# Modulated transformer block with attention, shared expert and routed mixture of experts

A Trainium2 kernel in raw Bass, and a series of changes to it. Each change is traced through the code, then its result is given.

The kernel runs five stages in turn: modulation rows, QKV projection, attention, output projection with routing and a shared expert, and routed experts. Each stage gives every engine its own instruction stream in a Block and orders the streams with counted semaphores, to whose wait values `Sem.wait` adds a fixed credit. In the projections and the experts' up and down products, float32 operands are split into a high and a low F32R part, and three matmuls per product restore most of the precision. In `stage_experts`, body(e, r, i) is software-pipelined: it transposes the gathered rows of expert e + 2, runs the up projection of expert e + 1 and the down projection of expert e. A one-hot matrix of batch indices is transposed into ps_o, copied to onehotT[q] and multiplied with the gate rows to give each slot its gate.

## The inputs

The reference program's inputs, by name, type and shape:

~~~text
L0_attn_x: float32 [8, 1024, 512]
L0_attn_w_q: float32 [512, 512]
L0_attn_b_q: float32 [512]
L0_attn_w_k: float32 [512, 512]
L0_attn_b_k: float32 [512]
L0_attn_w_v: float32 [512, 512]
L0_attn_b_v: float32 [512]
L0_attn_w_o: float32 [512, 512]
L0_attn_b_o: float32 [512]
L0_ffn_gate_w: float32 [32, 512]
L0_ffn_bias_corr: float32 [32]
L0_ffn_up_w: float32 [32, 256, 512]
L0_ffn_down_w: float32 [32, 512, 256]
L0_ffn_shared_up_w: float32 [1024, 512]
L0_ffn_shared_down_w: float32 [512, 1024]
L0_c: float32 [8, 512]
L0_wmod: float32 [512, 3072]
~~~

## The kernel

This version passes the check below. Parts that the changes do not touch are left out, as marked.

~~~python
import numpy as np
import concourse.bass as bass
from concourse import mybir
from contextlib import ExitStack
FP32 = mybir.dt.float32
F32R = mybir.dt.float32r
BF16 = mybir.dt.bfloat16
I32 = mybir.dt.int32
U32 = mybir.dt.uint32
ALU = mybir.AluOpType
ACT = mybir.ActivationFunctionType
AX = mybir.AxisListType
P = 128
NB, S, D = 8, 1024, 512
T = NB * S
DK = D // P
HD = 32
NG = D // P
GH = P // HD
UNIT = 512
UT = UNIT // P
HALVES = S // UNIT
NE, NGR, EPG = 32, 8, 4
TOPG, TOPK = 4, 4
HID, HS, CAP = 256, 1024, 256
ROUTE_SCALE = 2.5
EPS = 1e-5
MASKED = -1.0e30
QHI, QLO, KHI, KLO = range(4)
SLOTS = NE * CAP
M_SA, M_CA, M_GA, M_SB, M_CB, M_GB = range(6)
def raw(ap):
    return ap.bitcast(FP32)
class Chain:
    def __init__(self, eng, sem, base):
        self.eng, self.sem, self.base, self.n = eng, sem, base, 0
# ... lines 37 to 39 left out
    def wait(self):
        self.sem.wait(self.eng, self.base + self.n)
class Sem:
    def __init__(self, sem, credit):
        self.sem, self.credit = sem, credit
    def wait(self, eng, value):
        low = value if isinstance(value, int) else value.min_val
        if isinstance(value, int) and value <= 0:
            return
        assert isinstance(value, int) or low + self.credit > 0, (self.sem, low)
        eng.wait_ge(self.sem, value + self.credit)
def hold(eng, sem, value, mark):
    sem.wait(eng, value)
    eng.sem_inc(mark.sem, 1)
class Scope:
    def __init__(self, nc, ctx, prefix, credit=16):
        self.nc, self.ctx, self.prefix, self.credit, self.all = nc, ctx, prefix, credit, []
    def sb(self, name, shape, dt):
        return self.ctx.enter_context(self.nc.sbuf_tensor(self.prefix + name, shape, dt))
    def ps(self, name, shape=(P, 512), dt=FP32):
        return self.ctx.enter_context(self.nc.psum_tensor(self.prefix + name, list(shape), dt))
    def sem(self, name, credit=None):
        sem = Sem(self.ctx.enter_context(self.nc.semaphore(self.prefix + name)),
                  self.credit if credit is None else credit)
        self.all.append(sem)
        return sem
    def sems(self, name, n, credit=None):
        return [self.sem(f"{name}{i}", credit) for i in range(n)]
# ... lines 68 to 71 left out
STAT_LINKS, ROOT_LINKS = 2, 5
# ... lines 73 to 94 left out
def stage_modulation(nc, cT, wmod, mod_dram, h2_dram, info_dram, out):
    with ExitStack() as ctx:
# ... lines 97 to 105 left out
        SP_TILES = SLOTS // P
# ... lines 107 to 115 left out
        def _(sp):
            sp.dma_start(c_sb[:, :, :], cT.rearrange("(k p) b -> p k b", p=P)).then_inc(loaded.sem, 16)
            sp.dma_start(w_sb[:, :, :], wmod.rearrange("(k p) n -> p k n", p=P)).then_inc(loaded.sem, 16)
            info_done.wait(sp, 1)
            for r in range(CAP // P):
                sp.dma_start(h2_dram[T + r * P:T + (r + 1) * P, :], zero[:, :]).then_inc(stored.sem, 16)
                sp.dma_start(out[T + r * P:T + (r + 1) * P, :], zero[:, :]).then_inc(stored.sem, 16)
            sp.dma_start(info_dram.rearrange("(n p) c -> p n c", p=P), info[:, :, :]).then_inc(stored.sem, 16)
            sp.dma_start(mod_dram[NB:NB + 1, :, :].rearrange("b j d -> (b j) d"), zero[0:6, :]).then_inc(stored.sem, 16)
            ready.wait(sp, 1)
            sp.dma_start(mod_dram[0:NB, :, :], res[:, :, :]).then_inc(stored.sem, 16)
            stored.wait(sp, 16 * (2 * CAP // P + 3))
        @block.gpsimd
        def _(pool):
            pool.memset(zero[:, :], 0.0)
            pool.memset(info[:, :, :], 0.0)
            pool.iota(pad_i[:, :], pattern=[[0, NE], [P, CAP // P]], base=T, channel_multiplier=1).then_inc(pool_own.sem, 1)
            pool_own.wait(pool, 1)
            pool.tensor_copy(info[:, :, 0], pad_i[:, :]).then_inc(info_done.sem, 1)
        @block.scalar
        def _(act):
            loaded.wait(act, 32)
            act.activation(sig[:, :, :], c_sb[:, :, :], ACT.Sigmoid).then_inc(sig_done.sem, 1)
        @block.tensor
        def _(pe):
            silu_done.wait(pe, 1)
            for j in range(6):
                for k in range(DK):
                    last = pe.matmul(ps[j][:, :], silu[:, k, :], w_sb[:, k, j * D:(j + 1) * D],
                                     start=k == 0, stop=k == DK - 1)
                last.then_inc(mm.sem, 1)
        @block.vector
        def _(dve):
            chain = Chain(dve, own, 0)
            sig_done.wait(dve, 1)
            dve.tensor_tensor(silu[:, :, :], c_sb[:, :, :], sig[:, :, :], ALU.mult).then_inc(silu_done.sem, 1)
            for j in range(6):
                mm.wait(dve, j + 1)
                if j in (M_CA, M_CB):
                    last = dve.tensor_scalar_add(res[:, j, :], ps[j][:, :], 1.0)
                else:
                    last = dve.tensor_copy(res[:, j, :], ps[j][:, :])
            chain.done(last)
            chain.wait()
            for n, j in enumerate(gates):
                dve.tensor_scalar(sign[:, n, :], res[:, j, :], 0.0, 2.0, ALU.is_ge, ALU.mult)
                last = dve.tensor_scalar(mag[:, n, :], res[:, j, :], -1.0, 0.25, ALU.mult, ALU.max)
            chain.done(last)
            chain.wait()
            for n, j in enumerate(gates):
                last = dve.tensor_tensor(mag[:, n, :], mag[:, n, :], res[:, j, :], ALU.max)
            chain.done(last)
            chain.wait()
            for n, j in enumerate(gates):
                last = dve.scalar_tensor_tensor(res[:, j, :], sign[:, n, :], -1.0, mag[:, n, :],
                                                op0=ALU.add, op1=ALU.mult)
            last.then_inc(ready.sem, 1)
# ... lines 173 to 178 left out
def stage_qkv(nc, x, wqkvT, bqk, bv, mod_dram, qk_dram, v_dram):
    with ExitStack() as ctx:
# ... lines 181 to 196 left out
        RING, BANKS = 4, 6
# ... lines 198 to 210 left out
        NQK = 2 * NG
        NM = NQK + UT
        block = ctx.enter_context(nc.Block())
        LAST = NB - 1
        def steps(eng, body):
            with eng.Fori(0, LAST) as b:
                for half in range(HALVES):
                    body(b, half, True)
            for half in range(HALVES):
                body(LAST, half, half + 1 < HALVES)
# ... lines 221 to 266 left out
        def _(pool):
            make_identity(pool, ident, pool_own, 0)
            def modulate(u, half, b):
                mod_in.wait(pool, 32 * (b + 1))
                for t in range(UT):
                    norm_done.wait(pool, UT * u + t + 1)
                    xt = x_sb[half][:, t, :]
                    pool.tensor_tensor(xt, xt, mod[:, 1, :], ALU.mult).then_inc(mul_done.sem, 1)
                    mul_done.wait(pool, UT * u + t + 1)
                    pool.tensor_tensor(xt, xt, mod[:, 0, :], ALU.add).then_inc(h_done.sem, 1)
            modulate(0, 0, 0)
            def body(b, half, more):
                if more:
                    u = b * HALVES + half
                    modulate(u + 1, 1 - half, b + half)
            steps(pool, body)
        @block.scalar
        def _(act):
            for j in range(3):
                w_loaded.wait(act, 16 * (j + 1))
                act.activation(w_hi[j][:, :, :], wraw[:, :, :], ACT.Copy).then_inc(w_hi_done.sem, 1)
            consts.wait(act, 32)
            def root(u):
                var_done.wait(act, u + 1)
                act.activation(std[:, :], mv[:, :, 1], ACT.Sqrt).then_inc(std_done.sem, 1)
            root(0)
            def body(b, half, more):
                u = b * HALVES + half
                mm_done.wait(act, NM * (u - 1))
                for k in range(DK):
                    tr_done.wait(act, DK * u + k + 1)
                    act.activation(hT_hi[half][:, k, :], ps_t[k % 2][:, :], ACT.Copy).then_inc(hi_done.sem, 1)
                if more:
                    root(u + 1)
                for n in range(NQK):
                    mm_done.wait(act, NM * u + n + 1)
                    use = (NQK // RING) * u + n // RING
                    qk_out[n % RING].wait(act, 32 * use)
                    act.activation(out_hi[n % RING][:, :], ps_m[n % BANKS][:, :], ACT.Identity,
                                   bias=bqk_sb[:, n:n + 1]).then_inc(ehi_done.sem, 1)
            steps(act, body)
        @block.vector
        def _(dve):
# ... lines 310 to 313 left out
            LINKS = 1 + STAT_LINKS + ROOT_LINKS
# ... lines 315 to 381 left out
def stage_attention(nc, qk_dram, v_dram, o_dram):
    STACK = 3 * HD
    ROWS = STACK + 2
    KT = S // P
    QH = S // UNIT
    GROUPS = NB * NG
    SLOT = 3
    NPT = 2 * GH
    with ExitStack() as ctx:
# ... lines 391 to 421 left out
        HT = UNIT // P
        chunks = [(qh, kt) for qh in range(QH) for kt in
                  [0] + list(range(qh * HT + 1, (qh + 1) * HT)) + ([qh * HT] if qh else []) + list(range(1, qh * HT))]
        ENDS = [c for c in range(len(chunks)) if c + 1 == len(chunks) or chunks[c + 1][0] != chunks[c][0]]
        N1, NC = len(order1), len(chunks)
        NP = NC * GH
        TILES = [2, 3, 4, 4, 2, 3, 4, 4, 3, 3, 0, 0]
        TURN = NC - 2
# ... lines 430 to 440 left out
        def steps(step):
            LOOPS = (GROUPS - 3) // SLOT - 1
            def run(eng):
                first = Group(0, 0, 0)
                step(first, None)
                step(first.ahead(1), first)
                with eng.Fori(0, LOOPS) as i:
                    for j in range(SLOT):
                        prev = Group(i * SLOT, 0, i).ahead(j + 1)
                        step(prev.ahead(1), prev)
                for g in range(LOOPS * SLOT + 1, GROUPS):
                    prev = first.ahead(g)
                    step(prev.ahead(1) if g + 1 < GROUPS else None, prev)
            return run
# ... lines 455 to 497 left out
        def _(pool):
# ... lines 499 to 508 left out
            for i in range(SLOT):
                pool_own.wait(pool, n + 5 + i)
                pool.memset(raw(ks[i][STACK:ROWS, :, :]), 1.0).then_inc(pool_own.sem, 1)
            pool_own.wait(pool, n + 5 + SLOT)
            pool.sem_inc(consts.sem, 1)
            LINKS = 3
# ... lines 515 to 536 left out
        def _(act):
            act.preload_act_table_set("natural_log_exp_and_others")
            def take(group, qh, c):
                pv_done.wait(act, NC * group.g + c + 1)
                olo_done.wait(act, QH * group.g + qh - 1)
                act.activation(total_sb[qh][:, :], ps_sum[:, :], ACT.Copy).then_inc(t_free.sem, 1)
            def invert(group, qh, c):
                n = QH * group.g + qh + 1
# ... lines 545 to 572 left out
        def _(dve):
            def take(group, qh, c):
                pv_done.wait(dve, NC * group.g + c + 1)
                olo_done.wait(dve, QH * group.g + qh - 1)
                dve.tensor_copy(o32[qh][:, :], ps_o[:, :]).then_inc(o_free.sem, 1)
            def step(cur, prev):
                def maxima(lo, hi):
# ... lines 580 to 609 left out
        def _(pe):
            consts.wait(pe, 1)
            def step(cur, prev):
# ... lines 613 to 642 left out
                def turn():
                    max_done.wait(pe, N1 * (cur.g + 1))
                    pe.transpose(ps_s[0][0:GH * KT, 0:P], rowmax[:, :], ident[:, :]).then_inc(mt_done.sem, 1)
                if cur:
                    q_in[cur.slot].wait(pe, 96 * (cur.use + 1))
# ... lines 648 to 672 left out
                            weigh(group, (c - 1) % NC)
                        if group and h == 2:
                            total(group, (c - 1) % NC)
                if not cur:
                    weigh(prev, NC - 1)
                    total(prev, NC - 1)
            steps(step)(pe)
def stage_project_route_shared(nc, x, o_dram, mod_dram, woT, bo, gateT, bias, upT, downT, h2_dram, info_dram, out):
    UP = HS // P
    RING = 4
    with ExitStack() as ctx:
        s = Scope(nc, ctx, "ffn_")
        wo_hi, wo_lo = s.sb("wo_hi", [P, DK, D], F32R), s.sb("wo_lo", [P, DK, D], F32R)
        up_hi, up_lo = s.sb("up_hi", [P, DK, HS], F32R), s.sb("up_lo", [P, DK, HS], F32R)
        dn_hi, dn_lo = s.sb("dn_hi", [P, UP, D], F32R), s.sb("dn_lo", [P, UP, D], F32R)
        gt_hi, gt_lo = s.sb("gt_hi", [P, DK, NE], F32R), s.sb("gt_lo", [P, DK, NE], F32R)
        o_hi, o_lo = s.sb("o_hi", [P, NG, UNIT], F32R), s.sb("o_lo", [P, NG, UNIT], F32R)
        x_sb = [s.sb(f"x{p}", [P, UT, D], FP32) for p in range(2)]
        h2 = s.sb("h2", [P, UT, D], FP32)
        hT_hi, hT_lo = s.sb("hT_hi", [P, DK, UNIT], F32R), s.sb("hT_lo", [P, DK, UNIT], F32R)
        a_hi, a_lo = s.sb("a_hi", [P, UP, UNIT], F32R), s.sb("a_lo", [P, UP, UNIT], F32R)
        relu = [s.sb(f"relu{i}", [P, UNIT], FP32) for i in range(2)]
        att = s.sb("att", [P, D], FP32)
        mod = s.sb("mod", [P, 3, D], FP32)
        gb = s.sb("gb", [P, D], FP32)
        bo_sb = s.sb("bo", [P, D], FP32)
        bias_sb = s.sb("bias", [P, NE], FP32)
        ident = s.sb("ident", [P, P], FP32)
        before = s.sb("before", [P, P], BF16)
        ones = s.sb("ones", [P, P], BF16)
        stats, tmp = s.sb("stats", [P, UT, 6], FP32), s.sb("tmp", [P, UT, 3], FP32)
        mv, std, rstd = s.sb("mv", [P, UT, 2], FP32), s.sb("std", [P, UT], FP32), s.sb("rstd", [P, UT], FP32)
        UG = UT * NGR
# ... lines 706 to 717 left out
        sel, sel_acc = s.sb("sel", [P, UT, NE], BF16), s.sb("sel_acc", [P, NE], BF16)
        sel_sum = s.sb("sel_sum", [P, NE], FP32)
        place, over = s.sb("place", [P, UT, TOPK], FP32), s.sb("over", [P, UT, TOPK], FP32)
        tok_i, tok = s.sb("tok_i", [P, UT], I32), s.sb("tok", [P, UT], FP32)
        slot = [s.sb(f"slot{p}", [P, UT * TOPK], I32) for p in range(2)]
        info = [s.sb(f"info{p}", [P, UT * TOPK, 2], FP32) for p in range(2)]
        ps_t = [s.ps(f"ps_t{n}") for n in range(2)]
        ps_m = [s.ps(f"ps_m{n}") for n in range(RING)]
        ps_g, ps_pos = s.ps("ps_g"), s.ps("ps_pos")
        wraw = (h2, x_sb[1])
        w_in, w_hi_done, w_lo_done = s.sems("w_in", 2), s.sem("w_hi"), s.sem("w_lo")
        consts, pool_own, iotas, mark = s.sem("consts"), s.sem("pool_own"), s.sem("iotas"), s.sem("mark")
        o_in, x_in, mod_in, gb_in = s.sem("o_in"), s.sems("x_in", 2), s.sem("mod_in"), s.sem("gb_in")
        dve_own, var_done, std_done, norm_done = s.sem("dve_own"), s.sem("var"), s.sem("std"), s.sem("norm")
        mul_done, h_done = s.sem("mul"), s.sem("h")
        tr_done, hi_done, lo_done = s.sem("tr"), s.sem("hi"), s.sem("lo")
        gate_done, score_done, sel_done, pos_done = s.sem("gate"), s.sem("score"), s.sem("sel"), s.sem("pos")
        up_done, relu_done = s.sem("up"), s.sem("relu")
        sq_done, ahi_done, alo_done = s.sem("sq"), s.sem("ahi"), s.sem("alo")
        proj_done, att_done = s.sem("proj"), s.sem("att")
# ... lines 738 to 741 left out
        LAST = NB - 1
        def steps(eng, body):
            with eng.Fori(0, LAST) as b:
                for half in range(HALVES):
                    body(b, half, True)
            for half in range(HALVES):
                body(LAST, half, half + 1 < HALVES)
# ... lines 749 to 753 left out
        NW = len(pieces)
# ... lines 755 to 758 left out
        def _(sp):
            s.give_credit(sp)
            def load_o(b, half):
                for part, tile in ((0, o_hi), (1, o_lo)):
                    src = o_dram[part, bass.ds(b * NG, NG), :, half * UNIT:(half + 1) * UNIT]
                    sp.dma_start(raw(tile[:, :, :]), src.rearrange("g p t -> p g t")).then_inc(o_in.sem, 16)
            def load_x(b, half):
                src = x[bass.ds(b, 1), half * UNIT:(half + 1) * UNIT, :]
                sp.dma_start(x_sb[half][:, :, :], src.rearrange("o (t p) d -> p (o t) d", p=P)).then_inc(x_in[half].sem, 16)
            def load_mod(b):
                for m, j in enumerate((M_GA, M_CB, M_SB)):
# ... lines 770 to 772 left out
            def store_h2(b, half):
                u = b * HALVES + half
                h_done.wait(sp, UT * (u + 1))
                dst = h2_dram[bass.ds(u * UNIT, UNIT), :]
                sp.dma_start(dst.rearrange("(t p) d -> p t d", p=P), h2[:, :, :]).then_inc(h2_out.sem, 16)
            load_o(0, 0)
            load_x(0, 0)
# ... lines 780 to 783 left out
            for n in range(NW):
                if n >= 2:
                    w_lo_done.wait(sp, n - 1)
                sp.dma_start(raw_piece(n), pieces[n][0]).then_inc(w_in[n % 2].sem, 16)
            w_lo_done.wait(sp, NW)
            load_x(0, 1)
            proj_done.wait(sp, UT)
            load_o(0, 1)
            store_h2(0, 0)
            def body(b, half, more):
# ... lines 794 to 807 left out
                dst = out[bass.ds(u * UNIT, UNIT), :]
                sp.dma_start(dst.rearrange("(t p) d -> p t d", p=P), x_sb[half][:, :, :]).then_inc(x_out[half].sem, 16)
                if not (isinstance(b, int) and b == LAST):
                    x_out[half].wait(sp, 16 * (b + 1))
# ... lines 812 to 851 left out
        def _(act):
            for n in range(NW):
                w_in[n % 2].wait(act, 16 * (n // 2 + 1))
                act.activation(pieces[n][1], raw_piece(n), ACT.Copy).then_inc(w_hi_done.sem, 1)
            def root(u):
                var_done.wait(act, u + 1)
                act.activation(std[:, :], mv[:, :, 1], ACT.Sqrt).then_inc(std_done.sem, 1)
            root(0)
            def body(b, half, more):
                u = b * HALVES + half
                up_done.wait(act, UP * u)
                for k in range(DK):
                    tr_done.wait(act, DK * u + k + 1)
                    act.activation(hT_hi[:, k, :], ps_t[k % 2][:, :], ACT.Copy).then_inc(hi_done.sem, 1)
                down_done.wait(act, UT * u)
                def high(n):
                    sq_done.wait(act, UP * u + n + 1)
                    act.activation(a_hi[:, n, :], relu[n % 2][:, :], ACT.Copy).then_inc(ahi_done.sem, 1)
                for n in range(UP):
                    up_done.wait(act, UP * u + n + 1)
                    alo_done.wait(act, UP * u + n - 1)
                    act.activation(relu[n % 2][:, :], ps_m[n % RING][:, :], ACT.Relu).then_inc(relu_done.sem, 1)
                    if n:
                        high(n - 1)
                high(UP - 1)
                if more:
                    root(u + 1)
                gate_done.wait(act, u + 1)
                act.activation(score[:, :, :].rearrange("p t e -> p (t e)"), ps_g[:, 0:UT * NE], ACT.Sigmoid).then_inc(score_done.sem, 1)
            steps(act, body)
        @block.vector
        def _(dve):
# ... lines 884 to 889 left out
            for n in range(NW):
                w_hi_done.wait(dve, n + 1)
                dve.tensor_tensor(pieces[n][2], raw_piece(n), raw(pieces[n][1]), ALU.subtract).then_inc(w_lo_done.sem, 1)
            consts.wait(dve, 32)
            LINKS = 2 * UT + 1 + STAT_LINKS + ROOT_LINKS
            def attend(b, half):
# ... lines 896 to 900 left out
                for t in range(UT):
                    proj_done.wait(dve, UT * u + t + 1)
                    dve.tensor_tensor(att[:, :], ps_m[t % RING][:, :], bo_sb[:, :], ALU.add).then_inc(att_done.sem, 1)
                    att_done.wait(dve, UT * u + t + 1)
                    chain.done(dve.tensor_tensor(att[:, :], att[:, :], mod[:, 0, :], ALU.mult))
# ... lines 906 to 915 left out
                assert chain.n == LINKS
                tr_done.wait(dve, DK * u)
                h2_out.wait(dve, 16 * u)
                for t in range(UT):
                    dve.tensor_scalar(h2[:, t, :], xs[:, t, :], mv[:, t, 0:1], rstd[:, t:t + 1],
                                      ALU.subtract, ALU.mult).then_inc(norm_done.sem, 1)
            def groups(t):
                return t.rearrange("p (t g) -> p t g", t=UT)
            def choose(u):
# ... lines 925 to 927 left out
                pairs = biased[:, :, :].rearrange("p t (g r) -> p (t g) r", r=EPG)
                dve.tensor_tensor(pair_hi[:, :, :], pairs[:, :, 0::2], pairs[:, :, 1::2], ALU.max)
                dve.tensor_tensor(pair_lo[:, :, :], pairs[:, :, 0::2], pairs[:, :, 1::2], ALU.min)
                dve.drain()
                best, second, third = (grp[:, i, :] for i in range(3))
                dve.tensor_tensor(best, pair_hi[:, :, 0], pair_hi[:, :, 1], ALU.max)
                dve.tensor_tensor(second, pair_hi[:, :, 0], pair_hi[:, :, 1], ALU.min)
                dve.tensor_tensor(third, pair_lo[:, :, 0], pair_lo[:, :, 1], ALU.max)
                dve.drain()
                dve.tensor_tensor(second, second, third, ALU.max)
                dve.drain()
                dve.tensor_tensor(best, best, second, ALU.add)
                dve.drain()
                other = groups(best).unsqueeze(2).broadcast_to([P, UT, NGR, NGR])
                own = groups(best).unsqueeze(3).broadcast_to([P, UT, NGR, NGR])
                four = lambda t: t[:, :, :].rearrange("p (t g) h -> p t g h", t=UT)
                dve.tensor_tensor(four(ahead), other, own, ALU.is_gt)
                dve.tensor_tensor(four(ties), other, own, ALU.is_equal)
                dve.drain()
                dve.tensor_tensor(four(ties), four(ties), earlier[:, :, :].unsqueeze(1).broadcast_to([P, UT, NGR, NGR]), ALU.mult)
                dve.drain()
                dve.tensor_tensor(ahead[:, :, :], ahead[:, :, :], ties[:, :, :], ALU.add)
                dve.drain()
                dve.tensor_reduce(grp[:, 2, :], ahead[:, :, :], axis=AX.X, op=ALU.add)
                dve.memset(masked[:, :, :], 0.0)
                dve.drain()
                dve.tensor_single_scalar(chosen[:, :], grp[:, 2, :], float(TOPG), op=ALU.is_lt)
                dve.drain()
                dve.copy_predicated(masked[:, :, :].rearrange("p t (g r) -> p (t g) r", r=EPG),
                                    chosen[:, :].unsqueeze(2).broadcast_to([P, UG, EPG]), pairs)
                dve.drain()
                for t in range(UT):
                    dve.max(top[:, t, :], masked[:, t, :])
                dve.drain()
                for t in range(UT):
                    dve.max_index(top_idx[:, t, :], top[:, t, :], masked[:, t, :])
                dve.drain()
                dve.tensor_copy(expert[:, :, :], top_idx[:, :, 0:TOPK])
# ... lines 966 to 971 left out
                with nc.allow_low_precision("0 or 1"):
                    dve.tensor_reduce(sel[:, :, :], onehot[:, :, :, :].rearrange("p t k e -> p t e k"), axis=AX.X, op=ALU.add).then_inc(sel_done.sem, 1)
                dve.tensor_tensor(picked[:, :, :, :], onehot[:, :, :, :], score[:, :, :].unsqueeze(2).broadcast_to([P, UT, TOPK, NE]), ALU.mult)
                dve.drain()
# ... lines 976 to 1003 left out
            def body(b, half, more):
                u = b * HALVES + half
                for k in range(DK):
                    hi_done.wait(dve, DK * u + k + 1)
                    dve.tensor_tensor(hT_lo[:, k, :], ps_t[k % 2][:, :], raw(hT_hi[:, k, :]), ALU.subtract).then_inc(lo_done.sem, 1)
                def low(n):
                    ahi_done.wait(dve, UP * u + n + 1)
                    dve.tensor_tensor(a_lo[:, n, :], relu[n % 2][:, :], raw(a_hi[:, n, :]), ALU.subtract).then_inc(alo_done.sem, 1)
                for n in range(UP):
                    relu_done.wait(dve, UP * u + n + 1)
                    dve.tensor_tensor(relu[n % 2][:, :], relu[n % 2][:, :], relu[n % 2][:, :], ALU.mult).then_inc(sq_done.sem, 1)
                    if n:
                        low(n - 1)
# ... lines 1017 to 1021 left out
                for t in range(UT):
                    down_done.wait(dve, UT * u + t + 1)
                    if t:
                        out_done.wait(dve, UT * u + t)
                    dve.tensor_tensor(att[:, :], ps_m[t % RING][:, :], gb[:, :], ALU.mult).then_inc(fin_done.sem, 1)
                    fin_done.wait(dve, UT * u + t + 1)
                    dve.tensor_tensor(x_sb[half][:, t, :], x_sb[half][:, t, :], att[:, :], ALU.add).then_inc(out_done.sem, 1)
                give_slots(u, b, half)
            steps(dve, body)
        @block.tensor
        def _(pe):
            THREE = ((0, 0), (0, 1), (1, 0))
# ... lines 1034 to 1046 left out
            pool_own.wait(pe, 5)
            w_lo_done.wait(pe, 1)
            project(0, 0, lambda t: None)
            w_lo_done.wait(pe, NW)
            def body(b, half, more):
                u = b * HALVES + half
                h_done.wait(pe, UT * (u + 1))
                for k in range(DK):
                    lo_done.wait(pe, DK * u + k - 1)
                    for t in range(UT):
                        last = pe.transpose(ps_t[k % 2][:, t * P:(t + 1) * P], h2[:, t, k * P:(k + 1) * P], ident[:, :])
                    last.then_inc(tr_done.sem, 1)
                lo_done.wait(pe, DK * (u + 1))
                score_done.wait(pe, u)
                for t in range(UT):
                    cols = slice(t * P, (t + 1) * P)
                    last = exact(ps_g[:, t * NE:(t + 1) * NE], [((hT_hi[:, k, cols], hT_lo[:, k, cols]), (gt_hi[:, k, :], gt_lo[:, k, :]))
                                                               for k in range(DK)])
                last.then_inc(gate_done.sem, 1)
                for n in range(UP):
                    if n < RING:
                        fin_done.wait(pe, UT * (u - 1) + n + 1)
                    else:
                        relu_done.wait(pe, UP * u + n - RING + 1)
                    cols = slice(n * P, (n + 1) * P)
                    exact(ps_m[n % RING][:, :], [((up_hi[:, k, cols], up_lo[:, k, cols]), (hT_hi[:, k, :], hT_lo[:, k, :]))
                                                 for k in range(DK)]).then_inc(up_done.sem, 1)
                if more:
                    project(*((b, 1) if half == 0 else (b + 1, 0)), lambda t: relu_done.wait(pe, UP * u + UP - RING + t + 1))
                alo_done.wait(pe, UP * (u + 1))
                for t in range(UT):
                    if more:
                        att_done.wait(pe, UT * (u + 1) + t + 1)
                    else:
                        relu_done.wait(pe, UP * (u + 1))
                    cols = slice(t * P, (t + 1) * P)
                    exact(ps_m[t % RING][:, :], [((a_hi[:, n, cols], a_lo[:, n, cols]), (dn_hi[:, n, :], dn_lo[:, n, :]))
                                                 for n in range(UP)]).then_inc(down_done.sem, 1)
                sel_done.wait(pe, u + 1)
                slot_done.wait(pe, u)
# ... lines 1087 to 1094 left out
def stage_experts(nc, e_upT, e_downT, h2_dram, mod_dram, info_dram, out):
    J, HT = CAP // P, HID // P
    AHEAD, R = 2, 4
    NK = NB + 1
    with ExitStack() as ctx:
# ... lines 1100 to 1120 left out
        a_hi, a_lo = ([s.sb(f"{n}{p}", [P, HT, CAP], F32R) for p in two] for n in ("a_hi", "a_lo"))
        y = [s.sb(f"y{p}", [P, J, D], FP32) for p in two]
        ident = s.sb("ident", [P, P], FP32)
        ps_t = [s.ps(f"ps_t{n}") for n in range(2)]
        ps_u, ps_o = s.ps("ps_u"), s.ps("ps_o", (NK, CAP))
        ps_y, ps_g = ([s.ps(f"{n}{j}") for j in range(J)] for n in ("ps_y", "ps_g"))
        w_in = s.sems("w_in", 2)
        consts, pool_own, iota_done = s.sem("consts"), s.sem("pool_own"), s.sem("iota")
        x_in, added = s.sems("x_in", R, credit=0), s.sem("added", credit=0)
        mark, dve_mark, added_seen = s.sem("mark"), s.sem("dve_mark"), s.sem("added_seen")
        slots_done, gb_hi_done, gb_done = s.sem("slots"), s.sem("gb_hi"), s.sem("gb")
        get_done, aux_done = s.sem("get"), s.sem("aux")
        uphi_done, dnhi_done, uplo_done, dnlo_done = s.sem("uphi"), s.sem("dnhi"), s.sem("uplo"), s.sem("dnlo")
        tr_done, xhi_done, xlo_done = s.sem("tr"), s.sem("xhi"), s.sem("xlo")
        up_done, relu_done, sq_done = s.sem("up"), s.sem("relu"), s.sem("sq")
        ahi_done, alo_done = s.sem("ahi"), s.sem("alo")
        ot_done, oht_done, gate_done = s.sem("ot"), s.sem("oht"), s.sem("gate")
        y_mm, g_mm, y_done = s.sem("y_mm"), s.sem("g_mm"), s.sem("y")
        block = ctx.enter_context(nc.Block())
        def live(e):
            return not isinstance(e, int) or 0 <= e < NE
        def steps(eng, body):
            for e in range(-AHEAD, 0):
                body(e, R + e, -1)
            with eng.Fori(0, NE // R - 1) as i:
                for r in ring:
                    body(i * R + r, r, i)
            for r in ring:
                body(NE - R + r, r, NE // R - 1)
        @block.sync
        def _(sp):
            s.give_credit(sp)
            sp.dma_start(info[:, :, :], info_dram.rearrange("(n p) c -> p n c", p=P)).then_inc(consts.sem, 16)
            sp.dma_start(gb[:, :], mod_dram[:, M_GB, :]).then_inc(consts.sem, 16)
            def load(e, p):
                uplo_done.wait(sp, e - 1)
                dnlo_done.wait(sp, e - 1)
                sp.dma_start(upr[p][:, :, :], e_upT[bass.ds(e, 1), :, :].rearrange("o (k p) n -> p (o k) n", p=P)).then_inc(w_in[p].sem, 16)
                sp.dma_start(dnr[p][:, :, :], e_downT[bass.ds(e, 1), :, :].rearrange("o (k p) n -> p (o k) n", p=P)).then_inc(w_in[p].sem, 16)
            for e in two:
                load(e, e)
            with sp.Fori(1, NE // 2) as i:
                for p in two:
                    load(i * 2 + p, p)
# ... lines 1165 to 1194 left out
        def _(act):
            consts.wait(act, 32)
            act.activation(gb_hi[:, :], gb[:, :], ACT.Copy).then_inc(gb_hi_done.sem, 1)
            def body(e, r, i):
                half = i * (R // 2)
                if live(e + 2):
                    w_in[r % 2].wait(act, 32 * (half + (r + 2) // 2 + 1))
                    up_done.wait(act, e + 1)
                    act.activation(up_hi[r % 2][:, :, :], upr[r % 2][:, :, :], ACT.Copy).then_inc(uphi_done.sem, 1)
                if live(e + 1):
                    q = (r + 1) % 2
                    y_mm.wait(act, J * e)
                    act.activation(dn_hi[q][:, :, :], dnr[q][:, :, :], ACT.Copy).then_inc(dnhi_done.sem, 1)
                if live(e + 2):
                    for n in range(2):
                        tr_done.wait(act, 2 * (e + 2) + n + 1)
                        act.activation(xT_hi[r % 2][:, 2 * n:2 * n + 2, :].rearrange("p k c -> p (k c)"), ps_t[n][:, :], ACT.Copy).then_inc(xhi_done.sem, 1)
                if live(e + 1):
                    up_done.wait(act, e + 2)
                    alo_done.wait(act, e + 1)
                    act.activation(relu[:, :, :].rearrange("p n c -> p (n c)"), ps_u[:, :], ACT.Relu).then_inc(relu_done.sem, 1)
                    sq_done.wait(act, e + 2)
                    act.activation(a_hi[q][:, :, :], relu[:, :, :], ACT.Copy).then_inc(ahi_done.sem, 1)
                if live(e):
                    y_done.wait(act, J * e)
                    for j in range(J):
                        g_mm.wait(act, J * e + j + 1)
                        act.activation(gate[:, j, :], ps_g[j][:, :], ACT.Copy).then_inc(gate_done.sem, 1)
                if live(e + 1):
                    ot_done.wait(act, e + 2)
                    act.activation(onehotT[q][:, :], ps_o[:, :], ACT.Copy).then_inc(oht_done.sem, 1)
            steps(act, body)
        @block.vector
        def _(dve):
            consts.wait(dve, 32)
            dve.tensor_copy(tok_all[:, :], info[:, :, 0])
            iota_done.wait(dve, 1)
            dve.tensor_copy(iota[:, :], iota_i[:, :])
            dve.drain()
            dve.tensor_single_scalar(batch_i[:, :], tok_all[:, :], S.bit_length() - 1, op=ALU.logical_shift_right)
            for r in ring:
                dve.tensor_copy(tok_get[r][:, :], tok_all[:, r * J:(r + 1) * J]).then_inc(get_done.sem, 1)
            dve.drain()
            dve.tensor_copy(batch[:, :], batch_i[:, :]).then_inc(slots_done.sem, 1)
            gb_hi_done.wait(dve, 1)
            dve.tensor_tensor(gb_lo[:, :], gb[:, :], raw(gb_hi[:, :]), ALU.subtract).then_inc(gb_done.sem, 1)
            slots_done.wait(dve, 1)
            def body(e, r, i):
                if live(e + 1):
                    n, q = (r + 1) % R, (r + 1) % 2
                    cols = bass.ds((e + 1) * J, J)
                    hold(dve, added_seen, e - 3, dve_mark)
                    dve.tensor_copy(tok_add[n][:, :], tok_all[:, cols])
                    dve.tensor_copy(weight[n][:, :], info[:, cols, 1])
                    ot_done.wait(dve, e + 1)
                    dve.tensor_tensor(onehot[:, :, :], batch[:, cols].unsqueeze(2).broadcast_to([P, J, NK]),
                                      iota[:, :].unsqueeze(1).broadcast_to([P, J, NK]), ALU.is_equal).then_inc(aux_done.sem, 1)
                if live(e) and live(e + R):
                    hold(dve, tr_done, 2 * (e + 1), dve_mark)
                    dve.tensor_copy(tok_get[r][:, :], tok_all[:, bass.ds((e + R) * J, J)]).then_inc(get_done.sem, 1)
                if live(e + 2):
                    uphi_done.wait(dve, e + 3)
                    dve.tensor_tensor(up_lo[r % 2][:, :, :], upr[r % 2][:, :, :], raw(up_hi[r % 2][:, :, :]), ALU.subtract).then_inc(uplo_done.sem, 1)
                if live(e + 1):
                    dnhi_done.wait(dve, e + 2)
                    dve.tensor_tensor(dn_lo[q][:, :, :], dnr[q][:, :, :], raw(dn_hi[q][:, :, :]), ALU.subtract).then_inc(dnlo_done.sem, 1)
                if live(e + 2):
                    for n in range(2):
                        xhi_done.wait(dve, 2 * (e + 2) + n + 1)
                        dve.tensor_tensor(xT_lo[r % 2][:, 2 * n:2 * n + 2, :].rearrange("p k c -> p (k c)"), ps_t[n][:, :],
                                          raw(xT_hi[r % 2][:, 2 * n:2 * n + 2, :]).rearrange("p k c -> p (k c)"), ALU.subtract).then_inc(xlo_done.sem, 1)
                if live(e + 1):
                    relu_done.wait(dve, e + 2)
                    dve.tensor_tensor(relu[:, :, :], relu[:, :, :], relu[:, :, :], ALU.mult).then_inc(sq_done.sem, 1)
                    ahi_done.wait(dve, e + 2)
                    dve.tensor_tensor(a_lo[q][:, :, :], relu[:, :, :], raw(a_hi[q][:, :, :]), ALU.subtract).then_inc(alo_done.sem, 1)
                if live(e):
                    added_seen.wait(dve, e - 1)
                    gate_done.wait(dve, J * (e + 1))
                    for j in range(J):
                        y_mm.wait(dve, J * e + j + 1)
                        dve.scalar_tensor_tensor(y[r % 2][:, j, :], ps_y[j][:, :], weight[r][:, j:j + 1], gate[:, j, :],
                                                 op0=ALU.mult, op1=ALU.mult).then_inc(y_done.sem, 1)
            steps(dve, body)
        @block.tensor
        def _(pe):
            THREE = ((0, 0), (0, 1), (1, 0))
            pool_own.wait(pe, 2)
            gb_done.wait(pe, 1)
            def body(e, r, i):
                p, q = r % 2, (r + 1) % 2
                if live(e + 2):
                    slot = (r + 2) % R
                    x_in[slot].wait(pe, 16 * J * (i + (r + 2) // R + 1))
                    for n in range(2):
                        xlo_done.wait(pe, 2 * (e + 1) + n + 1)
                        for k in (2 * n, 2 * n + 1):
                            for j in range(J):
                                col = (k % 2) * CAP + j * P
                                last = pe.transpose(ps_t[n][:, col:col + P], xg[slot][:, j, k * P:(k + 1) * P], ident[:, :])
                        last.then_inc(tr_done.sem, 1)
                if live(e + 1):
                    xlo_done.wait(pe, 2 * (e + 2))
                    uplo_done.wait(pe, e + 2)
                    relu_done.wait(pe, e + 1)
                    for n in range(HT):
                        for k in range(DK):
                            for a, c in THREE:
                                last = pe.matmul(ps_u[:, n * CAP:(n + 1) * CAP], (up_hi, up_lo)[a][q][:, k, n * P:(n + 1) * P],
                                                 (xT_hi, xT_lo)[c][q][:, k, :], start=k + a + c == 0, stop=k == DK - 1 and a == 1)
                    last.then_inc(up_done.sem, 1)
                if live(e):
                    oht_done.wait(pe, e + 1)
                    gate_done.wait(pe, J * e)
                    for j in range(J):
                        for half in (gb_hi, gb_lo):
                            last = pe.matmul(ps_g[j][:, :], onehotT[p][:, j * P:(j + 1) * P], half[:, :], start=half is gb_hi, stop=half is gb_lo)
                        last.then_inc(g_mm.sem, 1)
                    alo_done.wait(pe, e + 1)
                    dnlo_done.wait(pe, e + 1)
                    y_done.wait(pe, J * e)
                    for j in range(J):
                        for n in range(HT):
                            for a, c in THREE:
                                last = pe.matmul(ps_y[j][:, :], (a_hi, a_lo)[a][p][:, n, j * P:(j + 1) * P],
                                                 (dn_hi, dn_lo)[c][p][:, n, :], start=n + a + c == 0, stop=n == HT - 1 and a == 1)
                        last.then_inc(y_mm.sem, 1)
                if live(e + 1):
                    aux_done.wait(pe, e + 2)
                    oht_done.wait(pe, e + 1)
                    for j in range(J):
                        last = pe.transpose(ps_o[:, j * P:(j + 1) * P], onehot[:, j, :], ident[:, :])
                    last.then_inc(ot_done.sem, 1)
            steps(pe, body)
def build(nc, x, cT, wmod, wqkvT, bqk, bv, woT, bo, gateT, bias, sh_upT, sh_downT, e_upT, e_downT, out):
    mod_dram = nc.dram_tensor("mod_rows", [NB + 1, 6, D], FP32, kind="Internal").ap()
    qk_dram = nc.dram_tensor("qk_parts", [4, NB * NG, P, S], FP32, kind="Internal").ap()
    v_dram = nc.dram_tensor("v_rows", [NB * NG, S, P], FP32, kind="Internal").ap()
    o_dram = nc.dram_tensor("o_parts", [2, NB * NG, P, S], FP32, kind="Internal").ap()
    h2_dram = nc.dram_tensor("h2_rows", [T + CAP, D], FP32, kind="Internal").ap()
    info_dram = nc.dram_tensor("slot_info", [SLOTS, 2], FP32, kind="Internal").ap()
    stage_modulation(nc, cT, wmod, mod_dram, h2_dram, info_dram, out)
    stage_qkv(nc, x, wqkvT, bqk, bv, mod_dram, qk_dram, v_dram)
    stage_attention(nc, qk_dram, v_dram, o_dram)
    stage_project_route_shared(nc, x, o_dram, mod_dram, woT, bo, gateT, bias, sh_upT, sh_downT, h2_dram, info_dram, out)
    stage_experts(nc, e_upT, e_downT, h2_dram, mod_dram, info_dram, out)
def kernel(L0_attn_x, L0_attn_w_q, L0_attn_b_q, L0_attn_w_k, L0_attn_b_k, L0_attn_w_v, L0_attn_b_v, L0_attn_w_o,
# ... lines 1342 to 1364 left out
    args = [nc.dram_tensor(n, v.shape, mybir.dt.from_np(v.dtype), kind="ExternalInput").ap() for n, v in arrays.items()]
    out = nc.dram_tensor("out", (T + CAP, D), FP32, kind="ExternalOutput").ap()
# ... lines 1367 to 1370 left out
~~~

## The check

Each version is built for the chip and then run in the instruction-level simulator with its race detector on. The run must end, and the outputs must be finite and agree with the reference within bounds. A version can fail by a data race (a PSUM bank conflict among them), a semaphore race, a deadlock, NaN or inf, wrong values, a read of memory that it has not written, or a refusal by the build. The simulator fills memory that was never written with NaN and refuses most reads of bytes that still belong to an earlier tile.

## Change 1, to the kernel above

~~~diff
--- before.py
+++ after.py
@@ -1127,7 +1127,7 @@
         w_in = s.sems("w_in", 2)
         consts, pool_own, iota_done = s.sem("consts"), s.sem("pool_own"), s.sem("iota")
         x_in, added = s.sems("x_in", R, credit=0), s.sem("added", credit=0)
-        mark, dve_mark, added_seen = s.sem("mark"), s.sem("dve_mark"), s.sem("added_seen")
+        mark, added_seen = s.sem("mark"), s.sem("added_seen")
         slots_done, gb_hi_done, gb_done = s.sem("slots"), s.sem("gb_hi"), s.sem("gb")
         get_done, aux_done = s.sem("get"), s.sem("aux")
         uphi_done, dnhi_done, uplo_done, dnlo_done = s.sem("uphi"), s.sem("dnhi"), s.sem("uplo"), s.sem("dnlo")
@@ -1213,6 +1213,8 @@
                     up_done.wait(act, e + 2)
                     alo_done.wait(act, e + 1)
                     act.activation(relu[:, :, :].rearrange("p n c -> p (n c)"), ps_u[:, :], ACT.Relu).then_inc(relu_done.sem, 1)
+                    ot_done.wait(act, e + 2)
+                    act.activation(onehotT[q][:, :], ps_o[:, :], ACT.Copy).then_inc(oht_done.sem, 1)
                     sq_done.wait(act, e + 2)
                     act.activation(a_hi[q][:, :, :], relu[:, :, :], ACT.Copy).then_inc(ahi_done.sem, 1)
                 if live(e):
@@ -1220,9 +1222,6 @@
                     for j in range(J):
                         g_mm.wait(act, J * e + j + 1)
                         act.activation(gate[:, j, :], ps_g[j][:, :], ACT.Copy).then_inc(gate_done.sem, 1)
-                if live(e + 1):
-                    ot_done.wait(act, e + 2)
-                    act.activation(onehotT[q][:, :], ps_o[:, :], ACT.Copy).then_inc(oht_done.sem, 1)
             steps(act, body)
         @block.vector
         def _(dve):
@@ -1243,14 +1242,14 @@
                 if live(e + 1):
                     n, q = (r + 1) % R, (r + 1) % 2
                     cols = bass.ds((e + 1) * J, J)
-                    hold(dve, added_seen, e - 3, dve_mark)
+                    added_seen.wait(dve, e - 3)
                     dve.tensor_copy(tok_add[n][:, :], tok_all[:, cols])
                     dve.tensor_copy(weight[n][:, :], info[:, cols, 1])
                     ot_done.wait(dve, e + 1)
                     dve.tensor_tensor(onehot[:, :, :], batch[:, cols].unsqueeze(2).broadcast_to([P, J, NK]),
                                       iota[:, :].unsqueeze(1).broadcast_to([P, J, NK]), ALU.is_equal).then_inc(aux_done.sem, 1)
                 if live(e) and live(e + R):
-                    hold(dve, tr_done, 2 * (e + 1), dve_mark)
+                    tr_done.wait(dve, 2 * (e + 1))
                     dve.tensor_copy(tok_get[r][:, :], tok_all[:, bass.ds((e + R) * J, J)]).then_inc(get_done.sem, 1)
                 if live(e + 2):
                     uphi_done.wait(dve, e + 3)
@@ -1303,6 +1302,11 @@
                                 last = pe.matmul(ps_u[:, n * CAP:(n + 1) * CAP], (up_hi, up_lo)[a][q][:, k, n * P:(n + 1) * P],
                                                  (xT_hi, xT_lo)[c][q][:, k, :], start=k + a + c == 0, stop=k == DK - 1 and a == 1)
                     last.then_inc(up_done.sem, 1)
+                    aux_done.wait(pe, e + 2)
+                    oht_done.wait(pe, e + 1)
+                    for j in range(J):
+                        last = pe.transpose(ps_o[:, j * P:(j + 1) * P], onehot[:, j, :], ident[:, :])
+                    last.then_inc(ot_done.sem, 1)
                 if live(e):
                     oht_done.wait(pe, e + 1)
                     gate_done.wait(pe, J * e)
@@ -1319,12 +1323,6 @@
                                 last = pe.matmul(ps_y[j][:, :], (a_hi, a_lo)[a][p][:, n, j * P:(j + 1) * P],
                                                  (dn_hi, dn_lo)[c][p][:, n, :], start=n + a + c == 0, stop=n == HT - 1 and a == 1)
                         last.then_inc(y_mm.sem, 1)
-                if live(e + 1):
-                    aux_done.wait(pe, e + 2)
-                    oht_done.wait(pe, e + 1)
-                    for j in range(J):
-                        last = pe.transpose(ps_o[:, j * P:(j + 1) * P], onehot[:, j, :], ident[:, :])
-                    last.then_inc(ot_done.sem, 1)
             steps(pe, body)
 def build(nc, x, cT, wmod, wqkvT, bqk, bv, woT, bo, gateT, bias, sh_upT, sh_downT, e_upT, e_downT, out):
     mod_dram = nc.dram_tensor("mod_rows", [NB + 1, 6, D], FP32, kind="Internal").ap()
~~~

The change moves the onehot transposes on the tensor engine and the copy into onehotT to earlier points in body, and replaces both dve_mark holds with plain waits. Two things are to be checked: whether every ps_o and onehotT[q] write follows the last read of the earlier contents, and whether the added_seen and tr_done waits alone order the tok_add, weight and tok_get rewrites after their last readers.

The transposes for expert e + 1 now follow `last.then_inc(up_done.sem, 1)`, still behind `oht_done.wait(pe, e + 1)`. One copy per expert raises oht_done, so expert e's copy, the last reader of ps_o, has ended. The new copy waits for ot_done at e + 2, one count per expert. The onehotT[q] it overwrites belonged to expert e - 1, whose gate matmuls the scalar engine awaited through g_mm one body earlier. The transposes need aux_done, from the head of the vector body, and oht_done, from the previous body. Neither needs the sq_done step behind the new wait, so no circle forms.

`hold` is `sem.wait(eng, value)` plus a mark increment; the values e - 3 and 2 * (e + 1) stay. The Trainium skill's PSUM page calls VectorE's queue strict FIFO, so the copies remain behind their waits. Body e - 1 already demanded added_seen at e - 2 before it rewrote the y of expert e - 3, so that expert's add, the last reader of this tok_add[n], has ended. Body e - 2's y_mm wait follows `y_done.wait(pe, J * e)`, which covers expert e - 3's weight reads. tr_done at 2 * (e + 1) follows transposes that waited x_in for expert e's rows.

Verdict: it passes the check.

Result: the version passed the check.

## Change 2, on top of change 1

~~~diff
--- before.py
+++ after.py
@@ -1323,6 +1323,12 @@
                                 last = pe.matmul(ps_y[j][:, :], (a_hi, a_lo)[a][p][:, n, j * P:(j + 1) * P],
                                                  (dn_hi, dn_lo)[c][p][:, n, :], start=n + a + c == 0, stop=n == HT - 1 and a == 1)
                         last.then_inc(y_mm.sem, 1)
+                if live(e + 1):
+                    aux_done.wait(pe, e + 2)
+                    oht_done.wait(pe, e + 1)
+                    for j in range(J):
+                        last = pe.transpose(ps_o[:, j * P:(j + 1) * P], onehot[:, j, :], ident[:, :])
+                    last.then_inc(ot_done.sem, 1)
             steps(pe, body)
 def build(nc, x, cT, wmod, wqkvT, bqk, bv, woT, bo, gateT, bias, sh_upT, sh_downT, e_upT, e_downT, out):
     mod_dram = nc.dram_tensor("mod_rows", [NB + 1, 6, D], FP32, kind="Internal").ap()
~~~

The change adds a second block of onehot transposes into ps_o, with its waits and its ot_done increment, after the y_mm matmuls in the tensor engine's body. Two things are to be checked: whether ot_done advances by the amount per expert that the scalar and vector waits assume, and whether the added transposes are ordered against the copy that reads ps_o and the next write of onehot.

Both blocks end in `last.then_inc(ot_done.sem, 1)`, so ot_done gains 2 per expert, while `ot_done.wait(act, e + 2)` and `ot_done.wait(dve, e + 1)` assume 1. After expert 0 the count is 2 net of credit. The copy for expert 1 would pass with none of expert 1's transposes done.

In body e = -1 the first block writes expert 0 into ps_o and raises ot_done to 1. `live(e)` is false there, so the second block is next in the tensor queue. aux_done already stands at 1, and `oht_done.wait(pe, e + 1)` has value 0, for which `Sem.wait` returns at once. Its two transposes write the same 9 partitions of ps_o again, while the scalar copy, released at 1, reads them.

The Trainium skill's PSUM page makes a TensorE write and a ScalarE read of one bank and quadrant at once a collision that the hardware does not arbitrate. This pair comes first: the vector engine rewrites onehot for expert 1 only after ahi_done reaches 1, which the scalar engine raises behind this copy. The access to ps_o is a race.

Verdict: it fails with a data race.

Result: the version failed with a data race.

~~~text
PsumBankConflict: PSUM bank conflict (core 0): Activation READ(exp_ps_o) and the earlier PE WRITE(exp_ps_o) both use PSUM bank 3, partitions 0-31, and nothing orders them: the earlier instruction is PE instruction #15940 and engine Activation is only synchronized with PE instructions through #15938. Two engines may not access one 2048-byte PSUM bank within the same 32-partition quadrant at the same time, reads included and whether or not their bytes overlap (here partitions 0-8 on PE and 0-8 on Activation): the bank is one single-ported RAM per partition and the hardware does not arbitrate. On trn2 the NEFF runs to completion and NRT reports TRAINIUM_NC_ERROR_TYPE_PSUM_COLLISION (NRT_EXEC_COMPLETED_WITH_ERR, code 1004), a colliding read can return corrupted data and a colliding Activation or DVE write is mostly dropped; measured for every pairing of a PE write, an Activation read or write and a DVE read or write in one block, clean across quadrants and across banks. Order the two with a semaphore wait, or put them on different banks. (neuron-cc's scheduler fences such pairs, in a pass concourse does not run; Tile serializes the accesses to each PSUM bank.)
[cut]
~~~

## Change 3, on top of change 1

~~~diff
--- before.py
+++ after.py
@@ -1222,6 +1222,9 @@
                     for j in range(J):
                         g_mm.wait(act, J * e + j + 1)
                         act.activation(gate[:, j, :], ps_g[j][:, :], ACT.Copy).then_inc(gate_done.sem, 1)
+                if live(e + 1):
+                    ot_done.wait(act, e + 2)
+                    act.activation(onehotT[q][:, :], ps_o[:, :], ACT.Copy).then_inc(oht_done.sem, 1)
             steps(act, body)
         @block.vector
         def _(dve):
@@ -1269,9 +1272,8 @@
                     dve.tensor_tensor(a_lo[q][:, :, :], relu[:, :, :], raw(a_hi[q][:, :, :]), ALU.subtract).then_inc(alo_done.sem, 1)
                 if live(e):
                     added_seen.wait(dve, e - 1)
-                    gate_done.wait(dve, J * (e + 1))
                     for j in range(J):
-                        y_mm.wait(dve, J * e + j + 1)
+                        gate_done.wait(dve, J * e + j + 1)
                         dve.scalar_tensor_tensor(y[r % 2][:, j, :], ps_y[j][:, :], weight[r][:, j:j + 1], gate[:, j, :],
                                                  op0=ALU.mult, op1=ALU.mult).then_inc(y_done.sem, 1)
             steps(dve, body)
~~~

The change adds a second copy of ps_o into onehotT[q] after the gate copies, and replaces the vector engine's gate_done and y_mm waits with one gate_done wait per j. Two things are to be checked: whether oht_done advances by the amount per expert that the tensor engine's waits assume, and whether gate_done at J * e + j + 1 implies that the matmuls into ps_y[j] have finished.

The version it starts from copies ps_o into onehotT[q] before the sq_done wait, and the added pair copies it again, each with `then_inc(oht_done.sem, 1)`. oht_done gains 2 per expert against `oht_done.wait(pe, e + 1)`. In body 0 the tensor engine may transpose expert 1 into ps_o after expert 0's first copy, while the second still reads it.

Gate copy j waits for y_done at J * e, which concerns earlier experts, and for g_mm at J * e + j + 1, and the tensor engine raises g_mm before it issues the ps_y matmuls of that expert. gate_done therefore says nothing about that expert's matmuls into ps_y[j], and the vector engine would read it unordered against those matmuls.

That read first arises in body 0. Body e = -1 comes earlier: `live(e)` is false, so behind the first write of onehotT[0] stand only sq_done at 1, the a_hi copy, a second ot_done wait at 1 and the second write. sq_done follows the Relu issued before the first copy, and ot_done already stood at 1. No wait covers the first write, so the second is a data race. These two are meant to carry equal values; the other two faults can give wrong ones.

Verdict: it fails with a data race.

Result: the version failed with a data race.

~~~text
RaceCondition: Single-core race (core 0)
WRITE(exp_onehotT0) without proper synchronization with prior op WRITE(exp_onehotT0) which is Activation instruction #2308, but this WRITE is only synchronized with Activation instructions through #2307.
Prior Instruction I-14146 : ACT Activation wait:S[exp_ot]>=17 out=[dt.float32r@exp_onehotT0_set:[[256, 9], [1, 256]]] in=[dt.float32@exp_ps_o_set:[[256, 9], [1, 256]], 0, 1, 0] func=ActivationFunctionType.Copy  update:S[exp_oht]++1
Current Instruction I-14150 : ACT Activation wait:S[exp_ot]>=17 out=[dt.float32r@exp_onehotT0_set:[[256, 9], [1, 256]]] in=[dt.float32@exp_ps_o_set:[[256, 9], [1, 256]], 0, 1, 0] func=ActivationFunctionType.Copy  update:S[exp_oht]++1
~~~
